# A change to a kernel

A Trainium2 kernel in raw Bass. Each change is traced through the code before it is run; then its result is given, and at the end why.

## The kernel

This version passes the check below.

~~~python
from contextlib import ExitStack
import numpy as np
import concourse.bass as bass
from concourse import mybir
P = 128
FEATURES = 27
DIM = 128
BATCH = 2048
CTX = 16
HID1, HID2 = 512, 256
TILES = BATCH // P
GROUP = 4
GROUPS = TILES // GROUP
WIDE = GROUP * P
QUAD = 32
QUADS = P // QUAD
SLOT = 7
TURNS = (FEATURES + 3) // 4
UNIT_SETS = 8
UNIT = UNIT_SETS * QUADS
UNITS = P // UNIT
TURNS_PER_BANK = GROUP * TURNS // 2
WEIGHT_LOADS = 5
def turn_slots(k):
    return min(4, FEATURES - 4 * k)
def tower(nc, ids, tables, ctx_rows, w1, b1, w2, b2, w3, out):
    fp32 = mybir.dt.float32
    ACT = mybir.ActivationFunctionType
    ALU = mybir.AluOpType
    with ExitStack() as stack:
        def sb(name, shape, dt=fp32):
            return stack.enter_context(nc.sbuf_tensor(name, shape, dt))
        def sem(name):
            return stack.enter_context(nc.semaphore(name))
        ids_sb = sb("ids_sb", [P, TILES * FEATURES], mybir.dt.int32)
        ids_now = sb("ids_now", [P, GROUP * FEATURES], mybir.dt.int32)
        rows = sb("rows", [P, GROUP, FEATURES, DIM])
        emb = sb("emb", [P, 2, P, QUAD])
        inter = sb("inter", [P, SLOT, WIDE])
        hid1 = sb("hid1", [P, HID1 // P, WIDE])
        hid2 = sb("hid2", [P, HID2 // P, WIDE])
        w1_sb = sb("w1_sb", [P, SLOT, HID1])
        w2_sb = sb("w2_sb", [P, HID1 // P, HID2])
        w3_sb = sb("w3_sb", [P, HID2 // P])
        b1_sb = sb("b1_sb", [P, HID1 // P])
        b2_sb = sb("b2_sb", [P, HID2 // P])
        ctx_sb = sb("ctx_sb", [P, TILES, CTX])
        ctx_t = sb("ctx_t", [P, BATCH])
        ident = sb("ident", [P, P])
        y_sb = sb("y_sb", [P, TILES])
        ps_t = [stack.enter_context(nc.psum_tensor(f"ps_t{i}", [P, 4, P], fp32)) for i in range(2)]
        ps_g = [stack.enter_context(nc.psum_tensor(f"ps_g{i}", [P, UNIT_SETS, P], fp32)) for i in range(2)]
        ps_h = [stack.enter_context(nc.psum_tensor(f"ps_h{i}", [P, WIDE], fp32)) for i in range(2)]
        ids_in = sem("ids_in")
        ids_staged = sem("ids_staged")
        pool_passed = sem("pool_passed")
        ctx_in = sem("ctx_in")
        weights_in = sem("weights_in")
        ident_zero = sem("ident_zero")
        ident_ready = sem("ident_ready")
        rows_in = [[sem(f"rows_in_{s}_{k}") for k in range(TURNS)] for s in range(GROUP)]
        turn_done = [sem(f"turn_done_{i}") for i in range(2)]
        turn_out = [sem(f"turn_out_{i}") for i in range(2)]
        pads_zero = sem("pads_zero")
        unit_done = [sem(f"unit_done_{i}") for i in range(2)]
        unit_out_dve = sem("unit_out_dve")
        unit_out_act = sem("unit_out_act")
        ctx_turned = sem("ctx_turned")
        ctx_t_ready = sem("ctx_t_ready")
        ctx_placed = sem("ctx_placed")
        layer1_done = sem("layer1_done")
        layer1_out = sem("layer1_out")
        layer2_done = sem("layer2_done")
        layer2_out = sem("layer2_out")
        layer3_done = sem("layer3_done")
        layer3_out = sem("layer3_out")
        out_stored = sem("out_stored")
        block = stack.enter_context(nc.Block())
        @block.sync
        def _(sp):
            sp.dma_start(ids_sb[:, :], ids).then_inc(ids_in, 16)
            sp.dma_start(ctx_sb[:, :, :], ctx_rows).then_inc(ctx_in, 16)
            sp.dma_start(w1_sb[:, :, :], w1).then_inc(weights_in, 16)
            sp.dma_start(w2_sb[:, :, :], w2).then_inc(weights_in, 16)
            sp.dma_start(b1_sb[:, :], b1).then_inc(weights_in, 16)
            sp.dma_start(b2_sb[:, :], b2).then_inc(weights_in, 16)
            sp.dma_start(w3_sb[:, :], w3).then_inc(weights_in, 16)
            sp.wait_ge(layer3_out, GROUPS + 1)
            sp.dma_start(out, y_sb[:, :]).then_inc(out_stored, 16)
            sp.wait_ge(out_stored, 16)
        @block.gpsimd
        def _(pool):
            nc.gpsimd.memset(ident[:, :], 0.0).then_inc(ident_zero, 1)
            pool.wait_ge(ident_zero, 1)
            nc.gpsimd.affine_select(out=ident[:, :], in_=ident[:, :], compare_op=ALU.not_equal, fill=1.0,
                                    base=0, pattern=[[-1, P]], channel_multiplier=1).then_inc(ident_ready, 1)
            pool.wait_ge(ids_in, 16)
            def gather_group(indices, g):
                for s in range(GROUP):
                    if g is not None:
                        last = (s + 1) * TURNS - 1
                        pool.wait_ge(turn_done[last % 2], (g - 1) * TURNS_PER_BANK + (last // 2 + 1))
                        pool.sem_inc(pool_passed, 1)
                    for f in range(FEATURES):
                        at = s * FEATURES + f
                        nc.gpsimd.indirect_dma_start(
                            rows[:, s, f, :], None, tables[f],
                            bass.IndirectOffsetOnAxis(ap=indices[:, at:at + 1], axis=0),
                        ).then_inc(rows_in[s][f // 4], 16)
            gather_group(ids_sb, None)
            with pool.Fori(1, GROUPS) as g:
                last = GROUP * TURNS - 1
                pool.wait_ge(turn_done[last % 2], g * TURNS_PER_BANK)
                pool.sem_inc(pool_passed, 1)
                nc.gpsimd.tensor_copy(ids_now[:, :], ids_sb[:, bass.ds(g * (GROUP * FEATURES), GROUP * FEATURES)]
                                      ).then_inc(ids_staged, 1)
                pool.wait_ge(ids_staged, g)
                pool.sem_inc(pool_passed, 1)
                gather_group(ids_now, g)
        @block.tensor
        def _(pe):
            pe.wait_ge(ident_ready, 1)
            pe.wait_ge(ctx_in, 16)
            for t in range(TILES):
                last = nc.tensor.transpose(ps_g[t // UNIT_SETS][0:CTX, t % UNIT_SETS, :], ctx_sb[:, t, :], ident[:, :])
            last.then_inc(ctx_turned, 1)
            pe.wait_ge(ctx_t_ready, 2)
            pe.wait_ge(pads_zero, 2)
            pe.wait_ge(weights_in, 16 * WEIGHT_LOADS)
            with pe.Fori(0, GROUPS) as g:
                for s in range(GROUP):
                    for k in range(TURNS):
                        turn = s * TURNS + k
                        pe.wait_ge(rows_in[s][k], (g + 1) * (16 * turn_slots(k)))
                        pe.wait_ge(turn_out[turn % 2], g * TURNS_PER_BANK + (turn // 2 + 1))
                        for i in range(turn_slots(k)):
                            last = nc.tensor.transpose(ps_t[turn % 2][:, i, :], rows[:, s, 4 * k + i, :], ident[:, :])
                        last.then_inc(turn_done[turn % 2], 1)
                    for i in range(2):
                        pe.wait_ge(turn_out[i], g * TURNS_PER_BANK + (((s + 1) * TURNS + 1 - i) // 2 + 1))
                    for u in range(UNITS):
                        unit = s * UNITS + u
                        pe.wait_ge(unit_out_dve, g * (GROUP * UNITS) + (unit + 1))
                        pe.wait_ge(unit_out_act, g * (GROUP * UNITS) + (unit + 1))
                        for c in range(UNIT_SETS):
                            b = u * UNIT + c * QUADS
                            last = nc.tensor.matmul(
                                ps_g[unit % 2][:, c, 0:QUADS * FEATURES].rearrange("p (b f) -> p b f", b=QUADS),
                                emb[:, s % 2, b:b + QUADS, :].rearrange("p b f -> p (b f)"),
                                emb[:, s % 2, b:b + QUADS, 0:FEATURES], start=True, stop=True)
                        last.then_inc(unit_done[unit % 2], 1)
                pe.wait_ge(unit_out_dve, (g + 1) * (GROUP * UNITS) + 2)
                pe.wait_ge(unit_out_act, (g + 1) * (GROUP * UNITS) + 2)
                pe.wait_ge(ctx_placed, g + 1)
                for c in range(HID1 // P):
                    if c < 2:
                        pe.wait_ge(layer3_out, g + 1)
                    else:
                        pe.wait_ge(layer1_out, g * (HID1 // P) + (c - 1))
                    for j in range(SLOT):
                        last = nc.tensor.matmul(ps_h[c % 2][:, :], w1_sb[:, j, c * P:(c + 1) * P], inter[:, j, :],
                                                start=(j == 0), stop=(j == SLOT - 1))
                    last.then_inc(layer1_done, 1)
                pe.wait_ge(layer1_out, (g + 1) * (HID1 // P))
                for c in range(HID2 // P):
                    for j in range(HID1 // P):
                        last = nc.tensor.matmul(ps_h[c % 2][:, :], w2_sb[:, j, c * P:(c + 1) * P], hid1[:, j, :],
                                                start=(j == 0), stop=(j == HID1 // P - 1))
                    last.then_inc(layer2_done, 1)
                pe.wait_ge(layer2_out, (g + 1) * (HID2 // P))
                for s in range(GROUP):
                    for j in range(HID2 // P):
                        last = nc.tensor.matmul(ps_h[0][:, s:s + 1], hid2[:, j, s * P:(s + 1) * P], w3_sb[:, j:j + 1],
                                                start=(j == 0), stop=(j == HID2 // P - 1))
                last.then_inc(layer3_done, 1)
        def copy_turn(engine, copy, s, k, g):
            turn, n = s * TURNS + k, turn_slots(k)
            engine.wait_ge(turn_done[turn % 2], g * TURNS_PER_BANK + (turn // 2 + 1))
            copy(emb[:, s % 2, :, 4 * k:4 * k + n], ps_t[turn % 2][:, 0:n, :].rearrange("p f b -> p b f")
                 ).then_inc(turn_out[turn % 2], 1)
        def copy_blocks(copy, unit, which, done):
            for j in which:
                for q in range(QUADS):
                    n = min(SLOT, FEATURES - q * SLOT)
                    to = inter[QUAD * q:QUAD * (q + 1), 0:n, unit * UNIT:(unit + 1) * UNIT]
                    last = copy(to.rearrange("p m (c b) -> p b c m", b=QUADS)[:, j],
                                ps_g[unit % 2][QUAD * j:QUAD * (j + 1), :,
                                               j * FEATURES + q * SLOT:j * FEATURES + q * SLOT + n])
            last.then_inc(done, 1)
        @block.vector
        def _(dve):
            dve.sem_inc(turn_out[0], 1)
            dve.sem_inc(unit_out_dve, 2)
            dve.sem_inc(layer3_out, 1)
            nc.vector.memset(emb[:, :, :, FEATURES:QUAD], 0.0).then_inc(pads_zero, 1)
            nc.vector.memset(inter[P - QUAD:P, SLOT - 1, :], 0.0).then_inc(pads_zero, 1)
            dve.wait_ge(ctx_turned, 1)
            nc.vector.tensor_copy(ctx_t[P - QUAD:P - QUAD + CTX, 0:BATCH // 2],
                                  ps_g[0][0:CTX, :, :].rearrange("p t b -> p (t b)")).then_inc(ctx_t_ready, 1)
            with dve.Fori(0, GROUPS) as g:
                for s in range(GROUP):
                    for k in range(TURNS):
                        if (s * TURNS + k) % 2 == 0:
                            copy_turn(dve, nc.vector.tensor_copy, s, k, g)
                    for unit in range(s * UNITS, (s + 1) * UNITS):
                        dve.wait_ge(unit_done[unit % 2], g * (GROUP * UNITS // 2) + (unit // 2 + 1))
                        copy_blocks(nc.vector.tensor_copy, unit, (0, 1), unit_out_dve)
                dve.wait_ge(layer3_done, g + 1)
                nc.vector.tensor_copy(y_sb[:, bass.ds(g * GROUP, GROUP)], ps_h[0][:, 0:GROUP]).then_inc(layer3_out, 1)
        @block.scalar
        def _(act):
            act.sem_inc(turn_out[1], 1)
            act.sem_inc(unit_out_act, 2)
            act.wait_ge(ctx_turned, 1)
            nc.scalar.copy(ctx_t[P - QUAD:P - QUAD + CTX, BATCH // 2:BATCH],
                           ps_g[1][0:CTX, :, :].rearrange("p t b -> p (t b)")).then_inc(ctx_t_ready, 1)
            act.wait_ge(ctx_t_ready, 2)
            act.wait_ge(pads_zero, 2)
            act.wait_ge(weights_in, 16 * WEIGHT_LOADS)
            with act.Fori(0, GROUPS) as g:
                for s in range(GROUP):
                    for k in range(TURNS):
                        if (s * TURNS + k) % 2 == 1:
                            copy_turn(act, nc.scalar.copy, s, k, g)
                    if s == 0:
                        nc.scalar.copy(inter[P - QUAD:P - QUAD + CTX, SLOT - 1, :],
                                       ctx_t[P - QUAD:P - QUAD + CTX, bass.ds(g * WIDE, WIDE)]).then_inc(ctx_placed, 1)
                    for unit in range(s * UNITS, (s + 1) * UNITS):
                        act.wait_ge(unit_done[unit % 2], g * (GROUP * UNITS // 2) + (unit // 2 + 1))
                        copy_blocks(nc.scalar.copy, unit, (2, 3), unit_out_act)
                for c in range(HID1 // P):
                    act.wait_ge(layer1_done, g * (HID1 // P) + (c + 1))
                    nc.scalar.activation(hid1[:, c, :], ps_h[c % 2][:, :], ACT.Relu, bias=b1_sb[:, c:c + 1]
                                         ).then_inc(layer1_out, 1)
                for c in range(HID2 // P):
                    act.wait_ge(layer2_done, g * (HID2 // P) + (c + 1))
                    nc.scalar.activation(hid2[:, c, :], ps_h[c % 2][:, :], ACT.Relu, bias=b2_sb[:, c:c + 1]
                                         ).then_inc(layer2_out, 1)
def spread_rows(w_top1):
    spread = np.zeros((P, SLOT, HID1), w_top1.dtype)
    first, second = np.triu_indices(FEATURES, k=1)
    spread[QUAD * (second // SLOT) + first, second % SLOT] = w_top1[:len(first)]
    spread[P - QUAD:P - QUAD + CTX, SLOT - 1] = w_top1[len(first):]
    return spread
def kernel(**inputs):
    import concourse.bacc as bacc
    from concourse.bass_utils import run_bass_kernel_spmd
    nc = bacc.Bacc("TRN2", target_bir_lowering=False, num_devices=1)
    arrays = {}
    def dram(name, a):
        arrays[name] = a = np.ascontiguousarray(a)
        return nc.dram_tensor(name, a.shape, mybir.dt.from_np(a.dtype), kind="ExternalInput").ap()
    x = {name: np.asarray(a) for name, a in inputs.items()}
    out = nc.dram_tensor("y", (BATCH, 1), mybir.dt.float32, kind="ExternalOutput").ap()
    tower(
        nc,
        dram("ids", x["ids"].reshape(P, TILES * FEATURES)),
        [dram(f"tbl_{f}", x[f"tbl_{f}"]) for f in range(FEATURES)],
        dram("dense_ctx", x["dense_ctx"].reshape(P, TILES, CTX)),
        dram("w1", spread_rows(x["W_top1"])),
        dram("b1", x["b_top1"].reshape(HID1 // P, P).T),
        dram("w2", x["W_top2"].reshape(HID1 // P, P, HID2).transpose(1, 0, 2)),
        dram("b2", x["b_top2"].reshape(HID2 // P, P).T),
        dram("w3", x["W_top3"].reshape(HID2 // P, P).T),
        out.rearrange("(p t) o -> p (t o)", p=P),
    )
    results = run_bass_kernel_spmd(nc, [arrays], core_ids=[0]).results[0]
    return results["y"]
~~~

## The check

Each version is built for the chip and then run in the instruction-level simulator with its race detector on. The run must end, and the outputs must be finite and agree with the reference within bounds. A version can fail by a data race, a semaphore race, a deadlock, NaN or inf, wrong values, a read of memory that it has not written, or a refusal by the build. The simulator fills memory that was never written with NaN and refuses most reads of bytes that still belong to an earlier tile.

## Change 1, to the kernel above

~~~diff
--- before.py
+++ after.py
@@ -9,22 +9,32 @@
 CTX = 16
 HID1, HID2 = 512, 256
 TILES = BATCH // P
-GROUP = 4
+GROUP = 2
 GROUPS = TILES // GROUP
 WIDE = GROUP * P
 QUAD = 32
 QUADS = P // QUAD
 SLOT = 7
-TURNS = (FEATURES + 3) // 4
 UNIT_SETS = 8
 UNIT = UNIT_SETS * QUADS
-UNITS = P // UNIT
-TURNS_PER_BANK = GROUP * TURNS // 2
-WEIGHT_LOADS = 5
+UNITS = WIDE // UNIT
+SMALL_ROWS = 1000
+CHUNKS = 8
+ROWS_P = SMALL_ROWS // CHUNKS
+SMALL = 8
+LARGE = FEATURES - SMALL
+TURNS = (LARGE + 3) // 4
+GROUP_TURNS = SMALL // 2 + GROUP * TURNS
+PER_BANK = GROUP_TURNS // 2
+CTX_AT = P - QUAD
 def turn_slots(k):
-    return min(4, FEATURES - 4 * k)
-def tower(nc, ids, tables, ctx_rows, w1, b1, w2, b2, w3, out):
-    fp32 = mybir.dt.float32
+    return min(4, LARGE - 4 * k)
+def small_turn(k):
+    return k // 2 if k < SMALL // 2 else k // 2 + TURNS
+def tile_turn(s, k):
+    return SMALL // 4 + k if s == 0 else SMALL // 2 + TURNS + k
+def tower(nc, ids, ids_small, large_tables, small_tables, ctx_t, w1_upper, w1_lower, b1, w2, b2, w3, out):
+    fp32, fp32r, int32 = mybir.dt.float32, mybir.dt.float32r, mybir.dt.int32
     ACT = mybir.ActivationFunctionType
     ALU = mybir.AluOpType
     with ExitStack() as stack:
@@ -32,42 +42,61 @@
             return stack.enter_context(nc.sbuf_tensor(name, shape, dt))
         def sem(name):
             return stack.enter_context(nc.semaphore(name))
-        ids_sb = sb("ids_sb", [P, TILES * FEATURES], mybir.dt.int32)
-        ids_now = sb("ids_now", [P, GROUP * FEATURES], mybir.dt.int32)
-        rows = sb("rows", [P, GROUP, FEATURES, DIM])
-        emb = sb("emb", [P, 2, P, QUAD])
-        inter = sb("inter", [P, SLOT, WIDE])
+        ids_sb = sb("ids_sb", [P, TILES * LARGE], int32)
+        ids_now = sb("ids_now", [P, GROUP, LARGE], int32)
+        rows = sb("rows", [P, GROUP, LARGE, DIM])
+        side = sb("side", [P, BATCH])
+        ids_row = sb("ids_row", [SMALL, WIDE], fp32r)
+        picks = sb("picks", [SMALL, SMALL, P], fp32r)
+        row_no = sb("row_no", [P, CHUNKS])
+        raw = sb("raw", [P, 2, CHUNKS * DIM])
+        low_h = sb("low_h", [P, HID1], fp32r)
+        low_raw = sb("low_raw", [P, HID1])
+        row_int = sb("row_int", [P, CHUNKS], int32)
+        table_h = sb("table_h", [P, SMALL, CHUNKS, DIM], fp32r)
+        table_l = sb("table_l", [P, SMALL, CHUNKS, DIM], fp32r)
+        onehot = sb("onehot", [P, 2, CHUNKS, WIDE], fp32r)
+        emb = sb("emb", [P, WIDE, QUAD])
+        inter_h = sb("inter_h", [P, SLOT, WIDE], fp32r)
+        inter_l = sb("inter_l", [P, SLOT, WIDE], fp32r)
         hid1 = sb("hid1", [P, HID1 // P, WIDE])
         hid2 = sb("hid2", [P, HID2 // P, WIDE])
-        w1_sb = sb("w1_sb", [P, SLOT, HID1])
+        w1_sb = sb("w1_sb", [P, SLOT, HID1], fp32r)
         w2_sb = sb("w2_sb", [P, HID1 // P, HID2])
         w3_sb = sb("w3_sb", [P, HID2 // P])
         b1_sb = sb("b1_sb", [P, HID1 // P])
         b2_sb = sb("b2_sb", [P, HID2 // P])
-        ctx_sb = sb("ctx_sb", [P, TILES, CTX])
-        ctx_t = sb("ctx_t", [P, BATCH])
         ident = sb("ident", [P, P])
         y_sb = sb("y_sb", [P, TILES])
-        ps_t = [stack.enter_context(nc.psum_tensor(f"ps_t{i}", [P, 4, P], fp32)) for i in range(2)]
+        ps_t = [stack.enter_context(nc.psum_tensor(f"ps_t{i}", [P, 4 * P], fp32)) for i in range(2)]
         ps_g = [stack.enter_context(nc.psum_tensor(f"ps_g{i}", [P, UNIT_SETS, P], fp32)) for i in range(2)]
-        ps_h = [stack.enter_context(nc.psum_tensor(f"ps_h{i}", [P, WIDE], fp32)) for i in range(2)]
+        ps_h = stack.enter_context(nc.psum_tensor("ps_h", [P, 2, WIDE], fp32))
+        ps_i = stack.enter_context(nc.psum_tensor("ps_i", [P, 2, WIDE], fp32))
         ids_in = sem("ids_in")
         ids_staged = sem("ids_staged")
         pool_passed = sem("pool_passed")
+        ids_small_in = sem("ids_small_in")
         ctx_in = sem("ctx_in")
         weights_in = sem("weights_in")
-        ident_zero = sem("ident_zero")
-        ident_ready = sem("ident_ready")
+        raw_in = [sem(f"raw_in_{i}") for i in range(2)]
+        raw_high = sem("raw_high")
+        raw_used = sem("raw_used")
+        const_zero = sem("const_zero")
+        const_made = sem("const_made")
+        pads_zero = sem("pads_zero")
+        picks_made = sem("picks_made")
+        row_no_made = sem("row_no_made")
+        low_made = sem("low_made")
+        ids_row_ready = sem("ids_row_ready")
+        ids_spread = sem("ids_spread")
+        onehot_ready = [sem(f"onehot_ready_{i}") for i in range(2)]
+        onehot_used = [sem(f"onehot_used_{i}") for i in range(2)]
         rows_in = [[sem(f"rows_in_{s}_{k}") for k in range(TURNS)] for s in range(GROUP)]
-        turn_done = [sem(f"turn_done_{i}") for i in range(2)]
+        transposed = sem("transposed")
         turn_out = [sem(f"turn_out_{i}") for i in range(2)]
-        pads_zero = sem("pads_zero")
-        unit_done = [sem(f"unit_done_{i}") for i in range(2)]
-        unit_out_dve = sem("unit_out_dve")
-        unit_out_act = sem("unit_out_act")
-        ctx_turned = sem("ctx_turned")
-        ctx_t_ready = sem("ctx_t_ready")
-        ctx_placed = sem("ctx_placed")
+        unit_done = sem("unit_done")
+        unit_high = sem("unit_high")
+        unit_low = sem("unit_low")
         layer1_done = sem("layer1_done")
         layer1_out = sem("layer1_out")
         layer2_done = sem("layer2_done")
@@ -75,12 +104,32 @@
         layer3_done = sem("layer3_done")
         layer3_out = sem("layer3_out")
         out_stored = sem("out_stored")
+        def block_aps(u, j, q, inter):
+            n = min(SLOT, FEATURES - q * SLOT)
+            to = inter[QUAD * q:QUAD * (q + 1), 0:n, u * UNIT:(u + 1) * UNIT]
+            of = ps_g[u % 2][QUAD * j:QUAD * (j + 1), :, j * FEATURES + q * SLOT:j * FEATURES + q * SLOT + n]
+            return to.rearrange("p m (c b) -> p b c m", b=QUADS)[:, j], of
+        def raw_arrived(n):
+            return sum(16 if m < SMALL else 32 for m in range(n % 2, n + 1, 2))
         block = stack.enter_context(nc.Block())
         @block.sync
         def _(sp):
             sp.dma_start(ids_sb[:, :], ids).then_inc(ids_in, 16)
-            sp.dma_start(ctx_sb[:, :, :], ctx_rows).then_inc(ctx_in, 16)
-            sp.dma_start(w1_sb[:, :, :], w1).then_inc(weights_in, 16)
+            sp.dma_start(side[0:SMALL, :].bitcast(int32), ids_small).then_inc(ids_small_in, 16)
+            for n in range(SMALL + SLOT):
+                if n >= 2:
+                    sp.wait_ge(raw_used, n - 1)
+                if n < SMALL:
+                    sp.dma_start(raw[0:ROWS_P, n % 2, :], small_tables[n].rearrange("(p c) d -> p (c d)", c=CHUNKS)
+                                 ).then_inc(raw_in[n % 2], 16)
+                else:
+                    j = n - SMALL
+                    sp.dma_start(raw[:, n % 2, 0:HID1], w1_upper[:, j, :]).then_inc(raw_in[n % 2], 16)
+                    sp.dma_start(raw[:, n % 2, HID1:2 * HID1], w1_lower[:, j, :]).then_inc(raw_in[n % 2], 16)
+                if n == 0:
+                    for copy in range(2):
+                        sp.dma_start(side[CTX_AT + copy * CTX:CTX_AT + (copy + 1) * CTX, :], ctx_t
+                                     ).then_inc(ctx_in, 16)
             sp.dma_start(w2_sb[:, :, :], w2).then_inc(weights_in, 16)
             sp.dma_start(b1_sb[:, :], b1).then_inc(weights_in, 16)
             sp.dma_start(b2_sb[:, :], b2).then_inc(weights_in, 16)
@@ -90,158 +139,295 @@
             sp.wait_ge(out_stored, 16)
         @block.gpsimd
         def _(pool):
-            nc.gpsimd.memset(ident[:, :], 0.0).then_inc(ident_zero, 1)
-            pool.wait_ge(ident_zero, 1)
+            def gather_tile(indices, s):
+                for i in range(LARGE):
+                    nc.gpsimd.indirect_dma_start(
+                        rows[:, s, i, :], None, large_tables[i],
+                        bass.IndirectOffsetOnAxis(ap=indices[:, i:i + 1], axis=0),
+                    ).then_inc(rows_in[s][i // 4], 16)
+            nc.gpsimd.memset(ident[:, :], 0.0).then_inc(const_zero, 1)
+            nc.gpsimd.memset(hid1[0:SMALL, :, :], 0.0).then_inc(const_zero, 1)
+            pool.wait_ge(const_zero, 2)
             nc.gpsimd.affine_select(out=ident[:, :], in_=ident[:, :], compare_op=ALU.not_equal, fill=1.0,
-                                    base=0, pattern=[[-1, P]], channel_multiplier=1).then_inc(ident_ready, 1)
+                                    base=0, pattern=[[-1, P]], channel_multiplier=1).then_inc(const_made, 1)
+            block_of = hid1[0:SMALL, :, :].rearrange("p c d -> p (c d)").rearrange("p (k d) -> p k d", k=SMALL)
+            nc.gpsimd.affine_select(out=block_of, in_=block_of, compare_op=ALU.not_equal, fill=1.0,
+                                    base=0, pattern=[[-1, SMALL], [0, P]], channel_multiplier=1).then_inc(const_made, 1)
+            nc.gpsimd.iota(row_int[:, :], pattern=[[1, CHUNKS]], base=0,
+                           channel_multiplier=CHUNKS).then_inc(const_made, 1)
             pool.wait_ge(ids_in, 16)
-            def gather_group(indices, g):
+            for s in range(GROUP):
+                gather_tile(ids_sb[:, s * LARGE:(s + 1) * LARGE], s)
+            with pool.Fori(1, GROUPS) as g:
                 for s in range(GROUP):
-                    if g is not None:
-                        last = (s + 1) * TURNS - 1
-                        pool.wait_ge(turn_done[last % 2], (g - 1) * TURNS_PER_BANK + (last // 2 + 1))
-                        pool.sem_inc(pool_passed, 1)
-                    for f in range(FEATURES):
-                        at = s * FEATURES + f
-                        nc.gpsimd.indirect_dma_start(
-                            rows[:, s, f, :], None, tables[f],
-                            bass.IndirectOffsetOnAxis(ap=indices[:, at:at + 1], axis=0),
-                        ).then_inc(rows_in[s][f // 4], 16)
-            gather_group(ids_sb, None)
-            with pool.Fori(1, GROUPS) as g:
-                last = GROUP * TURNS - 1
-                pool.wait_ge(turn_done[last % 2], g * TURNS_PER_BANK)
-                pool.sem_inc(pool_passed, 1)
-                nc.gpsimd.tensor_copy(ids_now[:, :], ids_sb[:, bass.ds(g * (GROUP * FEATURES), GROUP * FEATURES)]
-                                      ).then_inc(ids_staged, 1)
-                pool.wait_ge(ids_staged, g)
-                pool.sem_inc(pool_passed, 1)
-                gather_group(ids_now, g)
+                    pool.wait_ge(transposed, (g - 1) * (GROUP * TURNS) + (s + 1) * TURNS)
+                    pool.sem_inc(pool_passed, 1)
+                    nc.gpsimd.tensor_copy(ids_now[:, s, :], ids_sb[:, bass.ds(g * (GROUP * LARGE) + s * LARGE, LARGE)]
+                                          ).then_inc(ids_staged, 1)
+                    pool.wait_ge(ids_staged, (g - 1) * GROUP + (s + 1))
+                    pool.sem_inc(pool_passed, 1)
+                    gather_tile(ids_now[:, s, :], s)
         @block.tensor
         def _(pe):
-            pe.wait_ge(ident_ready, 1)
-            pe.wait_ge(ctx_in, 16)
-            for t in range(TILES):
-                last = nc.tensor.transpose(ps_g[t // UNIT_SETS][0:CTX, t % UNIT_SETS, :], ctx_sb[:, t, :], ident[:, :])
-            last.then_inc(ctx_turned, 1)
-            pe.wait_ge(ctx_t_ready, 2)
-            pe.wait_ge(pads_zero, 2)
-            pe.wait_ge(weights_in, 16 * WEIGHT_LOADS)
-            with pe.Fori(0, GROUPS) as g:
-                for s in range(GROUP):
-                    for k in range(TURNS):
-                        turn = s * TURNS + k
-                        pe.wait_ge(rows_in[s][k], (g + 1) * (16 * turn_slots(k)))
-                        pe.wait_ge(turn_out[turn % 2], g * TURNS_PER_BANK + (turn // 2 + 1))
-                        for i in range(turn_slots(k)):
-                            last = nc.tensor.transpose(ps_t[turn % 2][:, i, :], rows[:, s, 4 * k + i, :], ident[:, :])
-                        last.then_inc(turn_done[turn % 2], 1)
-                    for i in range(2):
-                        pe.wait_ge(turn_out[i], g * TURNS_PER_BANK + (((s + 1) * TURNS + 1 - i) // 2 + 1))
-                    for u in range(UNITS):
-                        unit = s * UNITS + u
-                        pe.wait_ge(unit_out_dve, g * (GROUP * UNITS) + (unit + 1))
-                        pe.wait_ge(unit_out_act, g * (GROUP * UNITS) + (unit + 1))
-                        for c in range(UNIT_SETS):
-                            b = u * UNIT + c * QUADS
-                            last = nc.tensor.matmul(
-                                ps_g[unit % 2][:, c, 0:QUADS * FEATURES].rearrange("p (b f) -> p b f", b=QUADS),
-                                emb[:, s % 2, b:b + QUADS, :].rearrange("p b f -> p (b f)"),
-                                emb[:, s % 2, b:b + QUADS, 0:FEATURES], start=True, stop=True)
-                        last.then_inc(unit_done[unit % 2], 1)
-                pe.wait_ge(unit_out_dve, (g + 1) * (GROUP * UNITS) + 2)
-                pe.wait_ge(unit_out_act, (g + 1) * (GROUP * UNITS) + 2)
-                pe.wait_ge(ctx_placed, g + 1)
-                for c in range(HID1 // P):
-                    if c < 2:
-                        pe.wait_ge(layer3_out, g + 1)
-                    else:
-                        pe.wait_ge(layer1_out, g * (HID1 // P) + (c - 1))
+            def spread_ids(k, g):
+                for i in range(2):
+                    last = nc.tensor.matmul(ps_i[:, i, :], picks[:, k + i, :], ids_row[:, :], start=True, stop=True)
+                last.then_inc(ids_spread, 1)
+            def look_up_small(k, g):
+                turn = small_turn(k)
+                pe.wait_ge(onehot_ready[k % 2], g * (SMALL // 2) + (k // 2 + 1))
+                if k % 2 == 1 and k + 1 < SMALL:
+                    spread_ids(k + 1, g)
+                if k % 2 == 0:
+                    pe.wait_ge(turn_out[turn % 2], g * PER_BANK + (turn // 2 + 1))
+                to = ps_t[turn % 2][:, (k % 2) * WIDE:(k % 2 + 1) * WIDE]
+                for c in range(CHUNKS):
+                    for part in (table_h, table_l):
+                        last = nc.tensor.matmul(to, part[0:ROWS_P, k, c, :], onehot[0:ROWS_P, k % 2, c, :],
+                                                start=(c == 0 and part is table_h),
+                                                stop=(c == CHUNKS - 1 and part is table_l))
+                last.then_inc(onehot_used[k % 2], 1)
+            def transpose_tile(s, g):
+                for k in range(TURNS):
+                    turn = tile_turn(s, k)
+                    pe.wait_ge(rows_in[s][k], (g + 1) * (16 * turn_slots(k)))
+                    pe.wait_ge(turn_out[turn % 2], g * PER_BANK + (turn // 2 + 1))
+                    for i in range(turn_slots(k)):
+                        last = nc.tensor.transpose(ps_t[turn % 2][:, i * P:(i + 1) * P], rows[:, s, 4 * k + i, :],
+                                                   ident[:, :])
+                    last.then_inc(transposed, 1)
+            def layer1(c, g):
+                if c == 0:
+                    pe.wait_ge(unit_low, (g + 1) * UNITS + 2)
+                    pe.wait_ge(layer3_out, g + 1)
+                else:
+                    pe.wait_ge(layer1_out, g * (HID1 // P) + c)
+                for part in (inter_h, inter_l):
                     for j in range(SLOT):
-                        last = nc.tensor.matmul(ps_h[c % 2][:, :], w1_sb[:, j, c * P:(c + 1) * P], inter[:, j, :],
-                                                start=(j == 0), stop=(j == SLOT - 1))
-                    last.then_inc(layer1_done, 1)
-                pe.wait_ge(layer1_out, (g + 1) * (HID1 // P))
-                for c in range(HID2 // P):
-                    for j in range(HID1 // P):
-                        last = nc.tensor.matmul(ps_h[c % 2][:, :], w2_sb[:, j, c * P:(c + 1) * P], hid1[:, j, :],
-                                                start=(j == 0), stop=(j == HID1 // P - 1))
-                    last.then_inc(layer2_done, 1)
+                        last = nc.tensor.matmul(ps_h[:, c % 2, :], w1_sb[:, j, c * P:(c + 1) * P], part[:, j, :],
+                                                start=(j == 0 and part is inter_h),
+                                                stop=(j == SLOT - 1 and part is inter_l))
+                last.then_inc(layer1_done, 1)
+            def layer2(c, g):
+                if c == 0:
+                    pe.wait_ge(layer1_out, (g + 1) * (HID1 // P))
+                else:
+                    pe.wait_ge(layer2_out, g * (HID2 // P) + c)
+                for j in range(HID1 // P):
+                    last = nc.tensor.matmul(ps_h[:, c, :], w2_sb[:, j, c * P:(c + 1) * P], hid1[:, j, :],
+                                            start=(j == 0), stop=(j == HID1 // P - 1))
+                last.then_inc(layer2_done, 1)
+            def layer3(g):
                 pe.wait_ge(layer2_out, (g + 1) * (HID2 // P))
                 for s in range(GROUP):
                     for j in range(HID2 // P):
-                        last = nc.tensor.matmul(ps_h[0][:, s:s + 1], hid2[:, j, s * P:(s + 1) * P], w3_sb[:, j:j + 1],
+                        last = nc.tensor.matmul(ps_h[:, 0, s:s + 1], hid2[:, j, s * P:(s + 1) * P], w3_sb[:, j:j + 1],
                                                 start=(j == 0), stop=(j == HID2 // P - 1))
                 last.then_inc(layer3_done, 1)
-        def copy_turn(engine, copy, s, k, g):
-            turn, n = s * TURNS + k, turn_slots(k)
-            engine.wait_ge(turn_done[turn % 2], g * TURNS_PER_BANK + (turn // 2 + 1))
-            copy(emb[:, s % 2, :, 4 * k:4 * k + n], ps_t[turn % 2][:, 0:n, :].rearrange("p f b -> p b f")
-                 ).then_inc(turn_out[turn % 2], 1)
-        def copy_blocks(copy, unit, which, done):
-            for j in which:
-                for q in range(QUADS):
-                    n = min(SLOT, FEATURES - q * SLOT)
-                    to = inter[QUAD * q:QUAD * (q + 1), 0:n, unit * UNIT:(unit + 1) * UNIT]
-                    last = copy(to.rearrange("p m (c b) -> p b c m", b=QUADS)[:, j],
-                                ps_g[unit % 2][QUAD * j:QUAD * (j + 1), :,
-                                               j * FEATURES + q * SLOT:j * FEATURES + q * SLOT + n])
-            last.then_inc(done, 1)
+            layers_behind = {0: lambda g: layer1(0, g), 1: lambda g: layer1(1, g), 2: lambda g: layer1(2, g),
+                             3: lambda g: layer1(3, g), 5: lambda g: layer2(0, g), 6: lambda g: layer2(1, g),
+                             7: layer3}
+            def look_up(g, first):
+                for k in range(SMALL):
+                    if first:
+                        pe.wait_ge(raw_used, k + 1)
+                    look_up_small(k, g)
+                    if not first and k in layers_behind:
+                        layers_behind[k](g - 1)
+                    if k == SMALL // 2 - 1:
+                        transpose_tile(0, g)
+                transpose_tile(1, g)
+            def multiply(g, last_group):
+                if not last_group:
+                    pe.wait_ge(ids_row_ready, g + 2)
+                    spread_ids(0, g + 1)
+                for i in range(2):
+                    pe.wait_ge(turn_out[i], (g + 1) * PER_BANK + 1)
+                for u in range(UNITS):
+                    pe.wait_ge(unit_low, g * UNITS + (u + 1))
+                    for c in range(UNIT_SETS):
+                        b = u * UNIT + c * QUADS
+                        last = nc.tensor.matmul(
+                            ps_g[u % 2][:, c, 0:QUADS * FEATURES].rearrange("p (b f) -> p b f", b=QUADS),
+                            emb[:, b:b + QUADS, :].rearrange("p b f -> p (b f)"),
+                            emb[:, b:b + QUADS, 0:FEATURES], start=True, stop=True)
+                    last.then_inc(unit_done, 1)
+            pe.wait_ge(const_made, 3)
+            pe.wait_ge(picks_made, 1)
+            pe.wait_ge(ids_row_ready, 1)
+            spread_ids(0, 0)
+            look_up(0, True)
+            pe.wait_ge(pads_zero, 1)
+            multiply(0, False)
+            pe.wait_ge(raw_used, SMALL + SLOT)
+            pe.wait_ge(weights_in, 16 * 4)
+            with pe.Fori(1, GROUPS - 1) as g:
+                look_up(g, False)
+                multiply(g, False)
+            look_up(GROUPS - 1, False)
+            multiply(GROUPS - 1, True)
+            for c in range(HID1 // P):
+                layer1(c, GROUPS - 1)
+            for c in range(HID2 // P):
+                layer2(c, GROUPS - 1)
+            layer3(GROUPS - 1)
+        @block.scalar
+        def _(act):
+            def copy_small(k, g):
+                turn = small_turn(k)
+                act.wait_ge(onehot_used[1], g * (SMALL // 2) + (k // 2 + 2))
+                nc.scalar.copy(emb[:, :, LARGE + k:LARGE + k + 2], ps_t[turn % 2][:, :].rearrange("p (f b) -> p b f", f=2)
+                               ).then_inc(turn_out[turn % 2], 1)
+            def copy_tile(s, g):
+                for k in range(TURNS):
+                    turn, n = tile_turn(s, k), turn_slots(k)
+                    act.wait_ge(transposed, g * (GROUP * TURNS) + (s * TURNS + k + 1))
+                    nc.scalar.copy(emb[:, s * P:(s + 1) * P, 4 * k:4 * k + n],
+                                   ps_t[turn % 2][:, 0:n * P].rearrange("p (f b) -> p b f", f=n)
+                                   ).then_inc(turn_out[turn % 2], 1)
+            def layer1_act(c, g):
+                act.wait_ge(layer1_done, g * (HID1 // P) + (c + 1))
+                nc.scalar.activation(hid1[:, c, :], ps_h[:, c % 2, :], ACT.Relu, bias=b1_sb[:, c:c + 1]
+                                     ).then_inc(layer1_out, 1)
+            def layer2_act(c, g):
+                act.wait_ge(layer2_done, g * (HID2 // P) + (c + 1))
+                nc.scalar.activation(hid2[:, c, :], ps_h[:, c, :], ACT.Relu, bias=b2_sb[:, c:c + 1]
+                                     ).then_inc(layer2_out, 1)
+            def layer3_act(g):
+                act.wait_ge(layer3_done, g + 1)
+                nc.scalar.copy(y_sb[:, bass.ds(g * GROUP, GROUP)], ps_h[:, 0, 0:GROUP]).then_inc(layer3_out, 1)
+            layers_behind = {0: lambda g: layer1_act(0, g), 1: lambda g: layer1_act(1, g),
+                             2: lambda g: layer1_act(2, g), 3: lambda g: layer1_act(3, g),
+                             5: lambda g: layer2_act(0, g), 6: lambda g: layer2_act(1, g), 7: layer3_act}
+            def look_up(g, first):
+                for k in range(SMALL):
+                    if k % 2 == 1:
+                        copy_small(k - 1, g)
+                    if not first and k in layers_behind:
+                        layers_behind[k](g - 1)
+                    if k == SMALL // 2 - 1:
+                        copy_tile(0, g)
+                copy_tile(1, g)
+            def high_parts(g):
+                for u in range(UNITS):
+                    act.wait_ge(unit_done, g * UNITS + (u + 1))
+                    if u == 0:
+                        nc.scalar.copy(inter_h[CTX_AT:P, SLOT - 1, :], side[CTX_AT:P, bass.ds(g * WIDE, WIDE)])
+                    for j in range(QUADS):
+                        for q in range(QUADS):
+                            to, of = block_aps(u, j, q, inter_h)
+                            last = nc.scalar.copy(to, of)
+                        last.then_inc(unit_high, 1)
+            act.sem_inc(turn_out[0], 1)
+            act.sem_inc(turn_out[1], 1)
+            act.sem_inc(layer3_out, 1)
+            for n in range(SMALL + SLOT):
+                act.wait_ge(raw_in[n % 2], raw_arrived(n))
+                if n < SMALL:
+                    nc.scalar.copy(table_h[0:ROWS_P, n, :, :].rearrange("p c d -> p (c d)"), raw[0:ROWS_P, n % 2, :]
+                                   ).then_inc(raw_high, 1)
+                else:
+                    nc.scalar.copy(w1_sb[:, n - SMALL, :], raw[:, n % 2, 0:HID1])
+                    act.wait_ge(raw_used, n)
+                    nc.scalar.copy(low_h[:, :], raw[:, n % 2, HID1:2 * HID1]).then_inc(raw_high, 1)
+            act.wait_ge(ctx_in, 32)
+            act.wait_ge(weights_in, 16 * 4)
+            look_up(0, True)
+            high_parts(0)
+            with act.Fori(1, GROUPS - 1) as g:
+                look_up(g, False)
+                high_parts(g)
+            look_up(GROUPS - 1, False)
+            high_parts(GROUPS - 1)
+            for c in range(HID1 // P):
+                layer1_act(c, GROUPS - 1)
+            for c in range(HID2 // P):
+                layer2_act(c, GROUPS - 1)
+            layer3_act(GROUPS - 1)
         @block.vector
         def _(dve):
-            dve.sem_inc(turn_out[0], 1)
-            dve.sem_inc(unit_out_dve, 2)
-            dve.sem_inc(layer3_out, 1)
-            nc.vector.memset(emb[:, :, :, FEATURES:QUAD], 0.0).then_inc(pads_zero, 1)
-            nc.vector.memset(inter[P - QUAD:P, SLOT - 1, :], 0.0).then_inc(pads_zero, 1)
-            dve.wait_ge(ctx_turned, 1)
-            nc.vector.tensor_copy(ctx_t[P - QUAD:P - QUAD + CTX, 0:BATCH // 2],
-                                  ps_g[0][0:CTX, :, :].rearrange("p t b -> p (t b)")).then_inc(ctx_t_ready, 1)
-            with dve.Fori(0, GROUPS) as g:
-                for s in range(GROUP):
-                    for k in range(TURNS):
-                        if (s * TURNS + k) % 2 == 0:
-                            copy_turn(dve, nc.vector.tensor_copy, s, k, g)
-                    for unit in range(s * UNITS, (s + 1) * UNITS):
-                        dve.wait_ge(unit_done[unit % 2], g * (GROUP * UNITS // 2) + (unit // 2 + 1))
-                        copy_blocks(nc.vector.tensor_copy, unit, (0, 1), unit_out_dve)
-                dve.wait_ge(layer3_done, g + 1)
-                nc.vector.tensor_copy(y_sb[:, bass.ds(g * GROUP, GROUP)], ps_h[0][:, 0:GROUP]).then_inc(layer3_out, 1)
-        @block.scalar
-        def _(act):
-            act.sem_inc(turn_out[1], 1)
-            act.sem_inc(unit_out_act, 2)
-            act.wait_ge(ctx_turned, 1)
-            nc.scalar.copy(ctx_t[P - QUAD:P - QUAD + CTX, BATCH // 2:BATCH],
-                           ps_g[1][0:CTX, :, :].rearrange("p t b -> p (t b)")).then_inc(ctx_t_ready, 1)
-            act.wait_ge(ctx_t_ready, 2)
-            act.wait_ge(pads_zero, 2)
-            act.wait_ge(weights_in, 16 * WEIGHT_LOADS)
-            with act.Fori(0, GROUPS) as g:
-                for s in range(GROUP):
-                    for k in range(TURNS):
-                        if (s * TURNS + k) % 2 == 1:
-                            copy_turn(act, nc.scalar.copy, s, k, g)
-                    if s == 0:
-                        nc.scalar.copy(inter[P - QUAD:P - QUAD + CTX, SLOT - 1, :],
-                                       ctx_t[P - QUAD:P - QUAD + CTX, bass.ds(g * WIDE, WIDE)]).then_inc(ctx_placed, 1)
-                    for unit in range(s * UNITS, (s + 1) * UNITS):
-                        act.wait_ge(unit_done[unit % 2], g * (GROUP * UNITS // 2) + (unit // 2 + 1))
-                        copy_blocks(nc.scalar.copy, unit, (2, 3), unit_out_act)
-                for c in range(HID1 // P):
-                    act.wait_ge(layer1_done, g * (HID1 // P) + (c + 1))
-                    nc.scalar.activation(hid1[:, c, :], ps_h[c % 2][:, :], ACT.Relu, bias=b1_sb[:, c:c + 1]
-                                         ).then_inc(layer1_out, 1)
-                for c in range(HID2 // P):
-                    act.wait_ge(layer2_done, g * (HID2 // P) + (c + 1))
-                    nc.scalar.activation(hid2[:, c, :], ps_h[c % 2][:, :], ACT.Relu, bias=b2_sb[:, c:c + 1]
-                                         ).then_inc(layer2_out, 1)
-def spread_rows(w_top1):
-    spread = np.zeros((P, SLOT, HID1), w_top1.dtype)
-    first, second = np.triu_indices(FEATURES, k=1)
-    spread[QUAD * (second // SLOT) + first, second % SLOT] = w_top1[:len(first)]
-    spread[P - QUAD:P - QUAD + CTX, SLOT - 1] = w_top1[len(first):]
-    return spread
+            def cast_ids(g):
+                nc.vector.tensor_copy(ids_row[:, :], side[0:SMALL, bass.ds(g * WIDE, WIDE)].bitcast(int32)
+                                      ).then_inc(ids_row_ready, 1)
+            def compare(k, g):
+                dve.wait_ge(ids_spread, g * (SMALL // 2) + (k // 2 + 1))
+                dve.wait_ge(onehot_used[k % 2], g * (SMALL // 2) + (k // 2 + 1))
+                nc.vector.tensor_tensor(
+                    onehot[0:ROWS_P, k % 2, :, :],
+                    ps_i[0:ROWS_P, k % 2, :].unsqueeze(1).to_broadcast([ROWS_P, CHUNKS, WIDE]),
+                    row_no[0:ROWS_P, :].unsqueeze(2).to_broadcast([ROWS_P, CHUNKS, WIDE]),
+                    ALU.is_equal).then_inc(onehot_ready[k % 2], 1)
+            def split_table(n):
+                dve.wait_ge(raw_high, n + 1)
+                nc.vector.tensor_tensor(
+                    table_l[0:ROWS_P, n, :, :].rearrange("p c d -> p (c d)"), raw[0:ROWS_P, n % 2, :],
+                    table_h[0:ROWS_P, n, :, :].rearrange("p c d -> p (c d)").bitcast(fp32),
+                    ALU.subtract).then_inc(raw_used, 1)
+            def split_weights(j):
+                n = SMALL + j
+                dve.wait_ge(raw_high, n + 1)
+                nc.vector.tensor_tensor(low_raw[:, :], raw[:, n % 2, HID1:2 * HID1], low_h[:, :].bitcast(fp32),
+                                        ALU.subtract).then_inc(low_made, 1)
+                dve.wait_ge(low_made, j + 1)
+                nc.vector.tensor_tensor(w1_sb[:, j, :], w1_sb[:, j, :].bitcast(fp32), low_raw[:, :], ALU.add
+                                        ).then_inc(raw_used, 1)
+            def low_parts(g, last_group):
+                for u in range(UNITS):
+                    for j in range(QUADS):
+                        dve.wait_ge(unit_high, g * (UNITS * QUADS) + (u * QUADS + j + 1))
+                        if u == 0 and j == 0:
+                            nc.vector.tensor_tensor(
+                                inter_l[CTX_AT:P, SLOT - 1, :], side[CTX_AT:P, bass.ds(g * WIDE, WIDE)],
+                                inter_h[CTX_AT:P, SLOT - 1, :].bitcast(fp32), ALU.subtract)
+                        for q in range(QUADS):
+                            to, of = block_aps(u, j, q, inter_l)
+                            high, _ = block_aps(u, j, q, inter_h)
+                            last = nc.vector.tensor_tensor(to, of, high.bitcast(fp32), ALU.subtract)
+                    last.then_inc(unit_low, 1)
+                    if not last_group and u in (1, 4):
+                        compare(u // 4, g + 1)
+            dve.sem_inc(onehot_used[0], 1)
+            dve.sem_inc(onehot_used[1], 1)
+            dve.sem_inc(unit_low, 2)
+            dve.wait_ge(const_made, 3)
+            nc.vector.tensor_copy(picks[:, :, :], hid1[0:SMALL, :, :].rearrange("p c d -> p (c d)")
+                                  .rearrange("p (k d) -> p k d", k=SMALL)).then_inc(picks_made, 1)
+            nc.vector.tensor_copy(row_no[:, :], row_int[:, :]).then_inc(row_no_made, 1)
+            dve.wait_ge(ids_small_in, 16)
+            cast_ids(0)
+            nc.vector.memset(emb[:, :, FEATURES:QUAD], 0.0).then_inc(pads_zero, 1)
+            dve.wait_ge(row_no_made, 1)
+            for k in range(SMALL - 2):
+                compare(k, 0)
+                split_table(k)
+            for k in range(SMALL - 2, SMALL):
+                split_table(k)
+            for j in range(SLOT):
+                split_weights(j)
+            for k in range(SMALL - 2, SMALL):
+                compare(k, 0)
+            cast_ids(1)
+            dve.wait_ge(ctx_in, 32)
+            low_parts(0, False)
+            with dve.Fori(1, GROUPS - 1) as g:
+                for k in range(2, SMALL):
+                    compare(k, g)
+                cast_ids(g + 1)
+                low_parts(g, False)
+            for k in range(2, SMALL):
+                compare(k, GROUPS - 1)
+            low_parts(GROUPS - 1, True)
+def spread_rows(w_top1, order):
+    upper = np.zeros((P, SLOT, HID1), w_top1.dtype)
+    lower = np.zeros((P, SLOT, HID1), w_top1.dtype)
+    place = np.argsort(order)
+    first, second = (place[i] for i in np.triu_indices(FEATURES, k=1))
+    n, m = np.minimum(first, second), np.maximum(first, second)
+    upper[QUAD * (m // SLOT) + n, m % SLOT] = w_top1[:len(first)]
+    lower[QUAD * (n // SLOT) + m, n % SLOT] = w_top1[:len(first)]
+    upper[CTX_AT:CTX_AT + CTX, SLOT - 1] = w_top1[len(first):]
+    lower[CTX_AT + CTX:P, SLOT - 1] = w_top1[len(first):]
+    return upper, lower
 def kernel(**inputs):
     import concourse.bacc as bacc
     from concourse.bass_utils import run_bass_kernel_spmd
@@ -251,13 +437,21 @@
         arrays[name] = a = np.ascontiguousarray(a)
         return nc.dram_tensor(name, a.shape, mybir.dt.from_np(a.dtype), kind="ExternalInput").ap()
     x = {name: np.asarray(a) for name, a in inputs.items()}
+    tables = [x[f"tbl_{f}"] for f in range(FEATURES)]
+    small = [f for f in range(FEATURES) if len(tables[f]) == SMALL_ROWS]
+    large = [f for f in range(FEATURES) if len(tables[f]) != SMALL_ROWS]
+    upper, lower = spread_rows(x["W_top1"], large + small)
     out = nc.dram_tensor("y", (BATCH, 1), mybir.dt.float32, kind="ExternalOutput").ap()
+    by_tile = x["ids"].reshape(P, TILES, FEATURES)
     tower(
         nc,
-        dram("ids", x["ids"].reshape(P, TILES * FEATURES)),
-        [dram(f"tbl_{f}", x[f"tbl_{f}"]) for f in range(FEATURES)],
-        dram("dense_ctx", x["dense_ctx"].reshape(P, TILES, CTX)),
-        dram("w1", spread_rows(x["W_top1"])),
+        dram("ids", by_tile[:, :, large].reshape(P, TILES * LARGE)),
+        dram("ids_small", by_tile[:, :, small].transpose(2, 1, 0).reshape(SMALL, BATCH)),
+        [dram(f"tbl_{f}", tables[f]) for f in large],
+        [dram(f"tbl_{f}", tables[f]) for f in small],
+        dram("dense_ctx", x["dense_ctx"].reshape(P, TILES, CTX).transpose(2, 1, 0).reshape(CTX, BATCH)),
+        dram("w1_upper", upper),
+        dram("w1_lower", lower),
         dram("b1", x["b_top1"].reshape(HID1 // P, P).T),
         dram("w2", x["W_top2"].reshape(HID1 // P, P, HID2).transpose(1, 0, 2)),
         dram("b2", x["b_top2"].reshape(HID2 // P, P).T),
~~~

### Trace

**Step 1, the diff in order.**
- Constants: GROUP 2, GROUPS 8, WIDE 256, UNITS 8, TURNS 5, GROUP_TURNS 14, PER_BANK 7; new turn numbering.
- SBUF: one-hot operands, fp32r tables, `side`, `raw`, split `inter_h`/`inter_l`, one-tile `emb` replaced by a WIDE one.
- PSUM: `ps_h` and `ps_i` take one bank each, two halves per bank.
- Semaphores: `transposed`, `unit_high`, `unit_low`, `onehot_*`, `raw_*` and others replace the old set.
- SP: staged table and weight loads through `raw`.
- Pool: constants, gathers of 19 large tables per tile.
- PE: lookups by one-hot matmul; the layers of g-1 run inside group g.
- ACT: all PSUM copies of `emb`, high parts, activations.
- DVE: compares, splits, low parts.
- Host: `spread_rows` returns two matrices; inputs are reordered.

**Step 2, space.** SBUF bytes per partition: ids_sb 1216, ids_now 152, rows 19456, side 8192, ids_row 1024, picks 4096, row_no and row_int 64, raw 8192, low_h and low_raw 4096, tables 65536, onehot 16384, emb 32768, inter 14336, hid 6144, w1 14336, w2 4096, w3 and biases 32, ident 512, y 64. The total is 200696 against about 212992. PSUM: ps_t 2 banks, ps_g 4, ps_h 1, ps_i 1, so 8.

**Step 3, turn numbers.** `small_turn` gives 0,0,1,1,7,7,8,8; `tile_turn` gives 2..6 and 9..13. PE and ACT both visit 0..13 in that order. Seven turns fall on each parity. Turn 0 of g waits `turn_out[0]` >= 7g+1, the initial 1 plus all earlier copies. An odd k writes the second half of the bank with no wait, before ACT may read: `copy_small` waits `onehot_used[1]` at 4g+k//2+2, the initial 1 plus the odd lookup. Its start flag clears the first half's bits, but the Trainium skill (PSUM) says only bits are cleared, and that first group is already closed.

**Step 4, can startup deadlock?** DVE runs compare and split for k=0..5. compare(2) needs `ids_spread` >= 2, issued by PE at k=1 after `onehot_ready[1]` >= 1 and `raw_used` >= 2, both available. compare(5) needs lookup 3, which needs no ACT copy. PE then stops at turn 2 on `turn_out[0]` >= 2, while ACT is still in its 15-step load loop. ACT needs `raw_used` >= n for n=8..14, and DVE issues splits 6, 7 and the seven weight splits before compare(6). So ACT leaves the loop, copies turn 0 and PE resumes. compare(6) then gets spread_ids(6) at PE's k=5.

**Step 5, raw staging.** SP waits `raw_used` >= n-1 before reusing the slot of n-2. `raw_arrived` gives 16,16,32,32..., then 96 at n=8 and 192 at n=14; loads sharing a semaphore are followed by a wait for their full total, and the next slot use is issued only later. `low_h` is rewritten after `raw_used` >= n. DVE's read of `low_raw` is closed by `dve.wait_ge(low_made, j + 1)`.

**Step 6, ps_i, ids_row and onehot.** Could a spread overwrite ids being compared? At odd k PE has waited for the ready counts of k-1 and k, so both halves of the bank were read. spread_ids(0,g+1) follows lookup 7. `cast_ids(g+1)` follows compare(7,g), which waited for the fourth spread of g. PE waits `ids_row_ready` >= g+2; the last such wait is 8, and casts 0..7 give 8. compare(k) waits for lookup k-2 through `onehot_used[k % 2]`. DVE's initial increments precede the compares that enable PE's, so no count has two meanings.

**Step 7, ps_g.** PE waits `unit_low` >= 8g+u+1 with 2 preloaded, so unit u-2 is finished. DVE reads quadrant j only after ACT's `unit_high` for j; ACT moves to quadrant j+1, or to the other tensor. The Trainium skill (PSUM) calls different quadrants of one bank clean. ACT cannot reach u+2 before DVE ends u. Counts: 32 per group, matching `UNITS * QUADS`. compare(0) and compare(1) of g+1 come at u=1 and u=4; their spread was issued before the units.

**Step 8, inter.** Is every byte written? Quadrants 0..2 have 7 slots, quadrant 3 has 6, and slot 6 of partitions 96..127 gets context on all 32 rows. Eight units of 32 samples cover 256. ACT's overwrite in g waits `unit_done` of g, after PE's layer1 of g-1, and layer1(0) waited for all `unit_low` of g-1.

**Step 9, delayed layers.** For g=1: layer1(0,0) waits `unit_low` >= 10 and `layer3_out` >= 1. layer1(c) waits for every earlier `layer1_out`, since both halves share a bank. ACT handles c=0..3 at its k=0..3, copying turn 0 at k=1 after PE's lookup 1, so no cycle. layer2(0) waits 4, layer2(1) waits 1, layer3 waits 2. A middle g=4 waits `layer3_out` >= 4, given by layer3_act(2) at k=7 of group 3. The tail runs g=7; SP waits 9 = 1+8. hid1's early use as scratch ends at `picks_made`, which PE awaits.

**Step 10, gathers.** Pool waits `transposed` >= 10(g-1)+5(s+1), which implies the old rows and offset reads are finished. rows_in waits are (g+1)*64, or 48 multiples for k=4. Last group: 512 and 384.

**Step 11, values.** row_int = 8p+c matches "(p c) d" over 125 partitions. Pick matrices are 1 where p==k. Upper weights sit at row n<column m, lower at row m>column n, and the Gram value is symmetric, so high and remainder weights occupy disjoint places; context uses two row sets. Ids up to 999 need ten bits. The skill does not give fp32r's width, but high-plus-low parts retain the remainder of tables, products and weights. Host column order t*128+p matches `emb[:, s * P...]`.

**Step 12, operands.** All SBUF pairs on DVE start in one quadrant; `block_aps` mixes one PSUM and one SBUF input, allowed. GpSimd touches no PSUM. Every fp32r matmul operand is written as fp32r. Table sizes are not printed: eight tables of exactly 1000 rows are assumed by the code. `emb` is rewritten only after PE's next-group lookup or transpose, behind the earlier multiply; pads 27..31 are separate columns awaited through `pads_zero`.

**Step 13, weighing.** No fault survives. The riskiest access is DVE re-reading `ps_g` beside ACT, closed by `dve.wait_ge(unit_high, ...)` per quadrant. What remains uncertain is fp32r handling and the unseen table sizes. The forecast is a pass.

Verdict before the run: it passes the check (chance of passing: 84 in 100).

### Result

The version passed the check.

## Why change 1 passed

A near version failed with a data race:

~~~text
PsumBankConflict: PSUM bank conflict (core 0): DVE READ(ps_i) and the earlier PE WRITE(ps_i) both use PSUM bank 7, partitions 0-31, and nothing orders them: the earlier instruction is PE instruction #2 and engine DVE is only synchronized with PE instructions through #1.
Prior Instruction I-388 :  PE Matmult out=[dt.float32@ps_i_set+256:[[512, 128], [1, 256]]] in=[dt.float32r@ids_row_set:[[256, 8], [1, 256]], dt.float32r@picks_set+128:[[1024, 8], [1, 128]]] start_tensor_calc=True stop_tensor_calc=True tile_size=(32, 128) tile_position=(0, 0)  update:S[ids_spread_1]++1
[cut]
~~~

From that version to this one (the hunks that bear on the fault; 2 others are left out):

~~~diff
--- before.py
+++ after.py
@@ -89,5 +89,5 @@
         low_made = sem("low_made")
         ids_row_ready = sem("ids_row_ready")
-        ids_spread = [sem(f"ids_spread_{i}") for i in range(2)]
+        ids_spread = sem("ids_spread")
         onehot_ready = [sem(f"onehot_ready_{i}") for i in range(2)]
         onehot_used = [sem(f"onehot_used_{i}") for i in range(2)]
@@ -171,9 +171,12 @@
         def _(pe):
             def spread_ids(k, g):
-                nc.tensor.matmul(ps_i[:, k % 2, :], picks[:, k, :], ids_row[:, :], start=True, stop=True
-                                 ).then_inc(ids_spread[k % 2], 1)
+                for i in range(2):
+                    last = nc.tensor.matmul(ps_i[:, i, :], picks[:, k + i, :], ids_row[:, :], start=True, stop=True)
+                last.then_inc(ids_spread, 1)
             def look_up_small(k, g):
                 turn = small_turn(k)
                 pe.wait_ge(onehot_ready[k % 2], g * (SMALL // 2) + (k // 2 + 1))
+                if k % 2 == 1 and k + 1 < SMALL:
+                    spread_ids(k + 1, g)
                 if k % 2 == 0:
                     pe.wait_ge(turn_out[turn % 2], g * PER_BANK + (turn // 2 + 1))
@@ -228,6 +233,4 @@
                         pe.wait_ge(raw_used, k + 1)
                     look_up_small(k, g)
-                    if k + 2 < SMALL:
-                        spread_ids(k + 2, g)
                     if not first and k in layers_behind:
                         layers_behind[k](g - 1)
@@ -238,6 +241,5 @@
                 if not last_group:
                     pe.wait_ge(ids_row_ready, g + 2)
-                    for k in range(2):
-                        spread_ids(k, g + 1)
+                    spread_ids(0, g + 1)
                 for i in range(2):
                     pe.wait_ge(turn_out[i], (g + 1) * PER_BANK + 1)
@@ -254,6 +256,5 @@
             pe.wait_ge(picks_made, 1)
             pe.wait_ge(ids_row_ready, 1)
-            for k in range(2):
-                spread_ids(k, 0)
+            spread_ids(0, 0)
             look_up(0, True)
             pe.wait_ge(pads_zero, 1)
@@ -350,5 +351,5 @@
                                       ).then_inc(ids_row_ready, 1)
             def compare(k, g):
-                dve.wait_ge(ids_spread[k % 2], g * (SMALL // 2) + (k // 2 + 1))
+                dve.wait_ge(ids_spread, g * (SMALL // 2) + (k // 2 + 1))
                 dve.wait_ge(onehot_used[k % 2], g * (SMALL // 2) + (k // 2 + 1))
                 nc.vector.tensor_tensor(
~~~

`ps_i` holds two halves of one 2 KiB bank (`[P, 2, WIDE]`, 2 × 256 fp32), so the halves cannot be ordered separately. The rule comes from the PSUM skill page (guard by bank and quadrant, not by address), and the message applies it.

In the near version each half had its own semaphore. `compare(0, 0)` waited only on `ids_spread[0]` while PE could still be writing the other half. The message shows exactly that: I-388 writes `ps_i_set+256`, updates `ids_spread_1`, and is PE instruction #2, while DVE is synchronized only through #1. The reading compare is likely `compare(0, 0)`; the message does not name it.

In this version `spread_ids` writes both halves and then runs `last.then_inc(ids_spread, 1)`, so `dve.wait_ge(ids_spread, ...)` admits a compare only when neither write is in flight. The TensorE page states that matmuls complete in program order, so one increment covers the pair.

The opposite side holds too. `spread_ids(k + 1, g)` runs only at odd k, after `onehot_ready[0]` and `onehot_ready[1]` have both been waited for, so both reads of the bank are finished. The pair for the next group is spread after lookup 7, under the same two waits.

The trace in hindsight. The forecast was right. Step 6 decided most of it: at odd k PE has waited for both ready counts, so no new pair is written under a compare. It did not state the other direction, the one in which the near version failed: a compare starting while the second half is still being written. `last.then_inc(ids_spread, 1)` closes that.

Step 1 is false at "one-tile emb replaced by a WIDE one": the old `emb` was `[P, 2, P, QUAD]`, two tiles of 128, the same 256 samples.

The pass settles step 13's doubts about fp32r handling and the table sizes for the simulator's check; how the split behaves on a chip is not run.

To carry over. When two halves of one PSUM bank pass between TensorE and a reader, check that each wait covers every write in flight to that bank, and that the next write waits for all its readers; disjoint columns do not separate them.
